# A change to a kernel

A Trainium2 kernel in raw Bass. Each change is traced through the code before it is run; then its result is given, and at the end why.

## The inputs

From the reference program:

~~~python
kernel_name = 'mk_metaformer_d1_conv_nchw512_r4_1ee51f'
~~~

The reference program's inputs, by name, type and shape:

~~~text
x: float32 [16, 128, 16, 16]
L0_conv_w_pw1: float32 [256, 128]
L0_conv_w_pw2: float32 [128, 256]
L0_conv_star_scale: float32 [1]
L0_conv_star_bias: float32 [1]
L0_conv_rw_fc1_w: float32 [64, 128, 1, 1]
L0_conv_rw_fc1_b: float32 [64]
L0_conv_rw_conv_w: float32 [64, 64, 1, 1]
L0_conv_rw_conv_b: float32 [64]
L0_conv_rw_fc2_w: float32 [1024, 64, 1, 1]
L0_conv_rw_fc2_b: float32 [1024]
L0_conv_sp_fc1_w: float32 [64, 128, 3, 3]
L0_conv_sp_fc1_b: float32 [64]
L0_conv_sp_fc2_w: float32 [1024, 64, 3, 3]
L0_conv_sp_fc2_b: float32 [1024]
L0_conv_complex_weights: float32 [16, 9, 4, 2]
L0_conv_spatial_weights: float32 [16, 16, 4]
L0_ffn_gate_w: float32 [8, 128]
L0_ffn_w1: float32 [8, 384, 128]
L0_ffn_w3: float32 [8, 384, 128]
L0_ffn_w2: float32 [8, 128, 384]
~~~

## The kernel

This version passes the check below. Parts that the changes do not touch are left out, as marked.

~~~python
from contextlib import ExitStack
import numpy as np
import concourse.bass as bass
from concourse import mybir
ALU = mybir.AluOpType
ACT = mybir.ActivationFunctionType
AX = mybir.AxisListType
F32 = mybir.dt.float32
F32R = mybir.dt.float32r
I32 = mybir.dt.int32
U32 = mybir.dt.uint32
F16 = mybir.dt.float16
ds = bass.ds
P = 128
DIM = 128
MED = 2 * DIM
NF = 4
SIZE = 16
FS = SIZE // 2 + 1
PIX = SIZE * SIZE
BATCH = 16
PAIRS = BATCH // 2
HALF = 64
TAPS = 9
PAD = SIZE + 2
NTOK = BATCH * PIX
TILES = NTOK // P
E = 8
HID = 384
HC = HID // P
SLOT_TILES = 2 * TILES + E
RUN_TILES = (2 * NTOK + E * (P - 1)) // P
BUFS = 8
AHEAD = 5
X_CHUNKS = (0, 1, 3, 5, PAIRS)
GROUPS = 4
GCOLS = 2 * TILES // GROUPS
EARLY = 4 * (PAIRS - 3)
LN_C_EPS = 1e-6
LN_T_EPS = 1e-5
def fourier_tables():
# ... lines 42 to 46 left out
    def at(ky, kx):
        return (ky % SIZE) * FS + kx
# ... lines 49 to 78 left out
    return (forward.transpose(1, 0, 2).astype(np.float32), inverse.transpose(1, 0, 2).astype(np.float32),
            np.ascontiguousarray(sel.astype(np.float32)))
def wait_done(eng, sem, count):
    if isinstance(count, int) and count <= 0:
        return
    eng.wait_ge(sem, count)
def wait_apart(eng, sem, count):
    if not isinstance(count, int):
        count = eng.to_reg(count)
        eng.wait_ge(sem, 1)
    wait_done(eng, sem, count)
def pair_loop(eng, step):
    step(0, 0)
    step(1, 1)
    with eng.Fori(1, PAIRS // 2 - 1) as n:
        for u in range(2):
            step(n * 2 + u, u)
    step(PAIRS - 2, 0)
    step(PAIRS - 1, 1)
def filter_loop(eng, step):
    for i in range(3):
        step(i, i % 2)
    with eng.Fori(1, PAIRS // 2 - 1) as n:
        for k in range(2):
            step(n * 2 + 1 + k, 1 - k)
    step(PAIRS - 1, 1)
def tile_loop(eng, step):
    for b in range(BUFS):
        step(b, b)
    with eng.Fori(1, SLOT_TILES // BUFS - 1) as n:
        for b in range(BUFS):
            step(n * BUFS + b, b)
    for b in range(RUN_TILES - (SLOT_TILES - BUFS)):
        step(SLOT_TILES - BUFS + b, b)
def first(i):
    return isinstance(i, int) and i == 0
def last(i, n):
    return isinstance(i, int) and i == n - 1
def deferred(i):
    return isinstance(i, int) and i >= PAIRS - 2
def flat(ap):
    return ap.rearrange("p a n -> p (a n)")
def metaformer(nc, io):
    with ExitStack() as ctx:
        def sb(name, shape, dt=F32):
            return ctx.enter_context(nc.sbuf_tensor(name, shape, dt))
        tn_dram = nc.dram_tensor("tn_dram", (NTOK, DIM), F32).ap()
        r_dram = nc.dram_tensor("r_dram", (2, 2, NF, PAIRS * 4 * P), F32).ap()
        y_dram = nc.dram_tensor("y_dram", (2 * NTOK + SLOT_TILES * P, DIM), F32).ap()
        ident = sb("ident", [P, P])
# ... lines 129 to 150 left out
        T = sb("T", [P, TILES, DIM])
# ... lines 152 to 155 left out
        tile_experts = sb("tile_experts", [1, SLOT_TILES // BUFS], I32)
# ... lines 157 to 160 left out
        xn = sb("xn", [P, 2, 4, DIM])
        xp = sb("xp", [P, 2, 2, PAD, PAD])
        xc = sb("xc", [P, 2, 512])
        s_all = sb("s_all", [P, PAIRS, SIZE, SIZE])
# ... lines 165 to 175 left out
        RS = sb("RS", [P, 2, 2, PAIRS, P], F32R)
# ... lines 177 to 182 left out
        with nc.sbuf_tensor("shared", [P, 7680], F32) as shared:
            pass
        sb("shared_low", [P, 7680 - E * HID])
        w3_hi = sb("w3_hi", [P, E * HID], F32R)
        rw2 = sb("rw2", [P, NF * MED])
        with nc.sbuf_tensor("star", [P, 2, PAIRS, 512], F32) as star, nc.sbuf_tensor("buf", [P, 8, 512], F32) as buf:
            pass
        w_lo = sb("w_lo", [P, 8192], F32R)
        nident = sb("nident", [P, P], F32R)
        xgt_hl = sb("xgt_hl", [P, 2, 2, P], F32R)
        relu_x, sq_x = buf[:, 0:2, :], buf[:, 2:4, :]
        fold = [[buf[:, 4 + 2 * u + e, :] for e in range(2)] for u in range(2)]
        vt_c = [[buf[:, 2 * u + m, :] for m in range(2)] for u in range(2)]
        tnt = [buf[:, 4, :], buf[:, 5, :]]
        sp2 = shared[:, 0:5 * NF * MED].rearrange("p (t n) -> p t n", t=5)
        sel, sel_b = spec[:, 0, PAIRS - 2:PAIRS, :], spec[0:SIZE * FS - P, 1, PAIRS - 2:PAIRS, :]
        def area(tensor, first_col):
            at = [first_col]
            def take(n):
                a = tensor[:, at[0]:at[0] + n]
                at[0] += n
                assert at[0] <= tensor.shape[1]
                return a
            return take
# ... lines 207 to 215 left out
        w2s = q(HC * E * DIM).rearrange("p (c n) -> p c n", c=HC)
# ... lines 217 to 234 left out
        hb = area(shared[:, :].bitcast(F16), 0)
        oh_s = [hb(P * GCOLS).rearrange("p (s n) -> p s n", n=GCOLS) for _ in range(2)]
        oh_j, oh_id = ([hb(SLOT_TILES * GCOLS).rearrange("p (j n) -> p j n", n=GCOLS) for _ in range(2)]
                       for _ in range(2))
        ff = area(shared[:, :], 0)
        xg, yo = ([ff(P) for _ in range(BUFS)] for _ in range(2))
        xgt = [[xgt_hl[:, u, h] for h in range(2)] for u in range(2)]
        silu, hid, hidt = ([ff(HID), ff(HID)] for _ in range(3))
        w1_hl = (RS[:].rearrange("p c g b m -> p (c g b m)")[:, 0:E * HID], w_lo[:, 0:E * HID])
        w3_hl = (w3_hi[:, :], w_lo[:, E * HID:2 * E * HID])
        w_chunks = [(n, c) for n in range(2) for c in range(E * HID // 512)]
        cc = area(star_area, 0)
        ya, yb = ([cc(512) for _ in range(PAIRS)] for _ in range(2))
        bank = [ctx.enter_context(nc.psum_tensor(f"bank{n}", [P, 512], F32)) for n in range(8)]
        ps_tr, ps_r, ps_pw, ps_x, ps_conv = bank[0], bank[1], bank[2:4], bank[4:6], bank[6:8]
        ps_w, ps_v, ps_y = bank[0:3], (bank[3:5], bank[5:7]), bank[7]
        ps_tot, ps_rank, ps_idx = bank[0], bank[1], bank[2]
        ps_lo = bank[3:7]
        p_x, p_y, p_h1, p_h3, p_ht = bank[0], bank[1], bank[2:4], bank[4:6], bank[6:8]
        S = {n: ctx.enter_context(nc.semaphore(n)) for n in (
            "ident_in consts_in tab_in x_in0 x_in1 x_in2 x_in3 route_in w1_in w3_in w2_in w_hi w_lo pad_zero coef_zero mhalf_set coef_ps "
            "coef_hi coef_lo coef_in a_stats a_aggr a_eps a_rstd a_norm a_tr a_xc a_xp a_pw a_conv a_rw1 a_relu_s "
            "a_relu_r a_rw2 a_rsum a_rows a_relu a_sq a_star a_fold a_dft a_spec r_cols r_full r_taps r_mm "
            "r_log r_max r_sub r_exp r_sum r_rec r_norm r_tr r_hi r_lo r_out0 r_out1 r_rows b_w b_sw b_p b_cross b_u b_y "
            "b_vt b_vts b_w2 b_t b_stats b_aggr b_eps b_rstd b_norm b_tn0 b_tn1 b_tr b_tnt "
# ... lines 260 to 262 left out
        S.update({f"{n}{b}": ctx.enter_context(nc.semaphore(f"{n}{b}")) for n in ("g_x", "y_out") for b in range(BUFS)})
        S.update({f"c_in{i}": ctx.enter_context(nc.semaphore(f"c_in{i}")) for i in range(PAIRS)})
        def star_at(j, i):
            return flat(star[:, j, ds(i, 1), :])
        def spec_at(lo, hi, e, i):
            return flat(spec[lo:hi, e, ds(i, 1), :])
        def tokens(i):
            return T[:, ds(i * 4, 4), :]
        CONSTS = 16 * 8
# ... lines 272 to 313 left out
            def store_tn(i, u):
                sp.wait_ge(S["b_norm"], i + 1)
                sp.dma_start(tn_dram[ds(i * (4 * P), 4 * P), :].rearrange("(p q) d -> p q d", p=P),
                             xn[:, u, :, :]).then_inc(S[f"b_tn{u}"], 16)
# ... lines 318 to 337 left out
        def _(pool):
# ... lines 339 to 344 left out
            def inv_std(aggr, added, done, eps, i, u):
                wait_apart(pool, S[aggr], i + 1)
                pool.tensor_scalar(var_eps[:, u, :], mv[:, u, :, 1], eps, None, ALU.add).then_inc(S[added], 1)
                wait_apart(pool, S[added], i + 1)
                pool.tensor_tensor(rstd[:, u, :], var_eps[:, u, :], mhalf[:, :], ALU.pow).then_inc(S[done], 1)
            def fold_rows(i, u):
                pool.wait_ge(S["a_star"], i * 2 + 2)
                wait_done(pool, S["a_dft"], i * 2 - 2)
                pool.tensor_tensor(fold[u][0], star_at(0, i), star_at(1, i), ALU.add).then_inc(S["a_fold"], 1)
                pool.tensor_tensor(fold[u][1], star_at(0, i), star_at(1, i), ALU.subtract)\
                    .then_inc(S["a_fold"], 1)
            def phase_a(i, u):
                if not deferred(i):
                    fold_rows(i, u)
                    inv_std("a_aggr", "a_eps", "a_rstd", LN_C_EPS, i + 2, u)
                if last(i, PAIRS):
                    fold_rows(PAIRS - 2, 0)
# ... lines 362 to 397 left out
            def spatial(i, u):
                for j in range(2):
                    pool.wait_ge(S["b_sw"], i * 2 + j + 1)
                    wait_done(pool, S["b_vt"], i * 2 - 2)
                    pool.tensor_tensor(u_c[u][j], star_at(j, i), sw_c[j], ALU.mult).then_inc(S["b_u"], 1)
            def spectral(i, u):
                for e in range(2):
                    pool.wait_ge(S["b_cross"], i * 2 + e + 1)
                    wait_done(pool, S["b_vt"], i * 2 - 2)
                    pool.tensor_tensor(y_c[u][e], prod[e], cross[e], ALU.add).then_inc(S["b_y"], 1)
            def phase_b(i, u):
                if not last(i, PAIRS):
                    spatial(i + 1, 1 - u)
                if not first(i):
                    inv_std("b_aggr", "b_eps", "b_rstd", LN_T_EPS, i - 1, 1 - u)
                if not last(i, PAIRS):
                    spectral(i + 1, 1 - u)
# ... lines 415 to 420 left out
            def gather(j):
                wait_done(pool, S["f_tr"], j - BUFS + 1)
                pool.indirect_dma_start(xg[j % BUFS], None, tn_dram, bass.IndirectOffsetOnAxis(
                    ap=idx_gather[:, j:j + 1], axis=0)).then_inc(S[f"g_x{j % BUFS}"], 16)
            def scatter(j):
                pool.wait_ge(S["f_ys"], j + 1)
                pool.indirect_dma_start(y_dram, bass.IndirectOffsetOnAxis(ap=idx_scatter[:, j:j + 1], axis=0),
                                        yo[j % BUFS], None).then_inc(S[f"y_out{j % BUFS}"], 16)
            pool.wait_ge(S["g_idx"], 1)
            for j in range(AHEAD):
                gather(j)
            for j in range(RUN_TILES):
                if j + AHEAD < RUN_TILES:
                    gather(j + AHEAD)
                if j == 2:
                    pool.wait_ge(S["s_idx"], 1)
                if j >= 2:
                    scatter(j - 2)
            for j in range(RUN_TILES - 2, RUN_TILES):
                scatter(j)
            for i in range(PAIRS):
                pool.wait_ge(S["c_weighed"], i + 1)
                tiles = T[:, 4 * i:4 * i + 4, :].rearrange("p t d -> p (t d)")
                pool.tensor_tensor(tiles, tiles, ya[i], ALU.add).then_inc(S["c_sum"], 1)
        @block.scalar
        def _(act):
            act.dma_start(ident[:, :], io["ident"]).then_inc(S["ident_in"], 16)
            act.dma_start(rw1[:, :], io["rw1"]).then_inc(S["consts_in"], 16)
            act.dma_start(star_sb[:, :], io["star_sb"].partition_broadcast(P)).then_inc(S["consts_in"], 16)
# ... lines 450 to 456 left out
            def image(i, u):
                act.wait_ge(S["a_tr"], i + 1)
                wait_done(act, S["a_rw1"], i - 1)
                act.activation(xc[:, u, :], ps_tr[:, :], ACT.Copy).then_inc(S["a_xc"], 1)
                wait_done(act, S["a_conv"], i - 1)
                act.activation(xp[:, u, :, 1:SIZE + 1, 1:SIZE + 1],
                               ps_tr[:, :].rearrange("p (g a b) -> p g a b", g=2, a=SIZE), ACT.Copy)\
                    .then_inc(S["a_xp"], 1)
            def star_relu(i):
                for j in range(2):
                    act.wait_ge(S["a_pw"], i * 2 + j + 1)
                    wait_done(act, S["a_sq"], i * 2 + j - 1)
                    act.activation(relu_x[:, j, :], ps_pw[j][:, :], ACT.Relu).then_inc(S["a_relu"], 1)
            def star_square(i):
                for j in range(2):
                    act.wait_ge(S["a_relu"], i * 2 + j + 1)
                    wait_done(act, S["a_star"], i * 2 + j - 1)
                    act.activation(sq_x[:, j, :], relu_x[:, j, :], ACT.Square).then_inc(S["a_sq"], 1)
            def phase_a(i, u):
# ... lines 476 to 489 left out
                act.activation(r2[:, :], ps_r[:, 0:PIX], ACT.Relu, bias=route1_b[:, 2:3],
                               accum_out=rsum[:, ds(i, 1)]).then_inc(S["a_rsum"], 1)
            act.wait_ge(S["pad_zero"], 1)
            image(0, 0)
# ... lines 494 to 496 left out
            act.activation(coef_hl[:, 0, 0:4 * P], ps_x[0][0:NF, :], ACT.Copy).then_inc(S["coef_hi"], 1)
            act.activation(coef_hl[:, 0, 4 * P:4 * P + PIX], sw_rows[:, :], ACT.Copy).then_inc(S["coef_hi"], 1)
            act.wait_ge(S["r_sub"], 1)
            lg_flat = lg[:].rearrange("p s f c b -> p (s f c b)")
# ... lines 501 to 506 left out
            def spatial(i):
                for j in range(2):
                    act.wait_ge(S["b_w"], i * 6 + j + 1)
                    wait_done(act, S["b_u"], i * 2 + j - 1)
                    act.activation(sw_c[j], ps_w[j][:, :], ACT.Copy).then_inc(S["b_sw"], 1)
            def branch_copy(i, u, m):
                act.wait_ge(S["b_vt"], i * 2 + m + 1)
                wait_done(act, S["b_w2"], i - 1)
                act.activation(vt_c[u][m], ps_v[u][m][:, :], ACT.Copy).then_inc(S["b_vts"], 1)
            def gate_copy(i, u):
                act.wait_ge(S["b_tr"], i + 1)
                wait_done(act, S["b_gate"], i - 1)
                act.activation(tnt[u], ps_v[1 - u][0][:, :], ACT.Copy).then_inc(S["b_tnt"], 1)
            def phase_b(i, u):
                if not last(i, PAIRS):
                    spatial(i + 1)
                branch_copy(i, u, 0)
                if not isinstance(i, int) or 2 <= i < PAIRS - 1:
                    gate_copy(i - 2, u)
                branch_copy(i, u, 1)
            spatial(0)
            filter_loop(act, phase_b)
            def weight_high(n):
                act.wait_ge(S[("w1_in", "w3_in")[n]], 16)
                act.wait_ge(S["b_w"], 6 * PAIRS)
                if n == 1:
                    act.wait_ge(S["b_vt"], 2 * PAIRS)
                act.activation((w1_hl, w3_hl)[n][0], (w1s, w3s)[n], ACT.Copy).then_inc(S["w_hi"], 1)
            def weight_low(k):
                n, c = w_chunks[k]
                act.wait_ge(S["w_dif"], k + 1)
                act.activation((w1_hl, w3_hl)[n][1][:, c * 512:(c + 1) * 512], ps_lo[k % 4][:, :], ACT.Copy)\
                    .then_inc(S["w_lo"], 1)
            act.activation(nident[:, :], ident[:, :], ACT.Copy, scale=-1.0).then_inc(S["w_neg"], 1)
            weight_high(0)
            gate_copy(PAIRS - 3, 1)
# ... lines 543 to 545 left out
            for k in range(4):
                weight_low(k)
            act.wait_ge(S["q_ready"], 1)
            act.activation(q_exp, q_diff, ACT.Exp).then_inc(S["q_exp_done"], 1)
            for k in range(4, len(w_chunks)):
                weight_low(k)
            def x_high(j, u):
                act.wait_ge(S["f_tr"], j + 1)
                wait_done(act, S["f_h"], j - 1)
                act.activation(xgt[u][0], p_x[:, 0:P], ACT.Copy).then_inc(S["f_xh"], 1)
            def hidden_copy(j, u):
                act.wait_ge(S["f_ht"], j + 1)
                wait_done(act, S["f_y"], j - 1)
                act.activation(hidt[u], p_ht[u][:, 0:HID], ACT.Copy).then_inc(S["f_hts"], 1)
            def step(j, u):
                if not last(j, RUN_TILES):
                    x_high(j + 1, 1 - u)
                act.wait_ge(S["f_h"], j + 1)
                wait_done(act, S["f_act"], j - 1)
                act.activation(silu[u], p_h1[u][:, 0:HID], ACT.Silu).then_inc(S["f_silu"], 1)
                if not first(j):
                    hidden_copy(j - 1, 1 - u)
            x_high(0, 0)
            tile_loop(act, lambda j, b: step(j, b % 2))
            hidden_copy(RUN_TILES - 1, (RUN_TILES - 1) % 2)
            def weigh(i):
                act.wait_ge(S[f"c_in{i}"], 32)
                for t in range(4):
                    cols = slice(t * DIM, (t + 1) * DIM)
                    op = act.activation(ya[i][:, cols], ya[i][:, cols], ACT.Copy,
                                        scale=mix[:, 0, 4 * i + t:4 * i + t + 1])
                op.then_inc(S["c_weighed"], 1)
# ... lines 578 to 587 left out
        def _(pe):
            pe.wait_ge(S["ident_in"], 16)
            def transposes(i, u):
                pe.wait_ge(S["a_norm"], i + 1)
                wait_done(pe, S["a_xp"], i)
                for t in range(4):
                    mm = pe.transpose(ps_tr[:, t * P:(t + 1) * P], xn[:, u, t, :], ident[:, :])
                mm.then_inc(S["a_tr"], 1)
            def star_matmul(i, u):
                pe.wait_ge(S["a_xc"], i + 1)
                for j in range(2):
                    wait_done(pe, S["a_relu"], i * 2 + j - 1)
                    for g in range(2):
                        mm = pe.matmul(ps_pw[j][:, g * MED:(g + 1) * MED],
                                       xc[:, u, (2 * g + j) * P:(2 * g + j + 1) * P], wp1[:, :], start=True, stop=True)
                    mm.then_inc(S["a_pw"], 1)
            def forward(i, u):
                for e in range(2):
                    pe.wait_ge(S["a_fold"], i * 2 + e + 1)
                    wait_done(pe, S["a_spec"], i * 2 + e - 1)
                    pe.matmul(ps_x[e][:, :], fwd[:, e, :], fold[u][e], start=True, stop=True).then_inc(S["a_dft"], 1)
            def phase_a(i, u):
# ... lines 610 to 615 left out
                for t in range(TAPS):
                    for g in range(2):
                        mm = pe.matmul(ps_conv[u][HALF * g:HALF * g + HALF, 0:PIX], sp1[:, t, :],
                                       xp[:, u, g, t // 3:t // 3 + SIZE, t % 3:t % 3 + SIZE],
                                       start=(t == 0), stop=(t == TAPS - 1))
                mm.then_inc(S["a_conv"], 1)
                wait_done(pe, S["a_rsum"], i)
                for g in range(2):
# ... lines 624 to 668 left out
            def filters(i, order):
                free = ((("b_cross", i * 2 - 1),), (("b_p", i * 2),), (("b_cross", i * 2),),
                        (("b_sw", i * 2 + 1),), (("b_sw", i * 2 + 2),), (("b_p", i * 2 + 1),))
                for n in order:
                    for name, count in free[n]:
                        wait_done(pe, S[name], count)
                    pe.matmul(ps_w[n % 3][:, :], coef[:, ring[n], :],
                              RS[:, :, :, ds(i, 1), :].rearrange("r c g b m -> r g c (b m)"), start=True, stop=True)\
                        .then_inc(S["b_w"], 1)
# ... lines 678 to 697 left out
            def project(i, u):
                pe.wait_ge(S["b_vts"], i * 2 + 2)
                wait_done(pe, S["b_t"], i)
                for t in range(4):
                    for m in range(2):
                        mm = pe.matmul(ps_y[:, t * P:(t + 1) * P], vt_c[u][m][:, t * P:(t + 1) * P], wp2[:, m, :],
                                       start=(m == 0), stop=(m == 1))
                mm.then_inc(S["b_w2"], 1)
            def turn_tokens(i, u):
                pe.wait_ge(S["b_norm"], i + 1)
                wait_done(pe, S["b_vts"], min(2 * PAIRS, i * 2 + 4) if isinstance(i, int) else i * 2 + 4)
                for t in range(4):
                    mm = pe.transpose(ps_v[1 - u][0][:, t * P:(t + 1) * P], xn[:, u, t, :], ident[:, :])
                mm.then_inc(S["b_tr"], 1)
            def gating(i, u):
                pe.wait_ge(S["b_tnt"], i + 1)
                for t in range(4):
                    mm = pe.matmul(ps_v[1 - u][1][:, t * P:(t + 1) * P], tnt[u][:, t * P:(t + 1) * P], gate[:, :],
                                   start=True, stop=True)
                mm.then_inc(S["b_gate"], 1)
            def phase_b(i, u):
                lagging = not isinstance(i, int) or 2 <= i < PAIRS - 1
# ... lines 720 to 741 left out
            def weight_rest(k):
                n, c = w_chunks[k]
                cols = slice(c * 512, (c + 1) * 512)
                pe.wait_ge(S["w_hi"], n + 1)
                wait_done(pe, S["w_lo"], k - 3)
                pe.matmul(ps_lo[k % 4][:, :], ident[:, :], (w1s, w3s)[n][:, cols], start=True, stop=False)
                pe.matmul(ps_lo[k % 4][:, :], nident[:, :], (w1_hl, w3_hl)[n][0][:, cols], start=False, stop=True)\
                    .then_inc(S["w_dif"], 1)
# ... lines 750 to 760 left out
            for g in range(GROUPS):
                pe.wait_ge(S["q_oh_ready"], g + 1)
                for n in range(GCOLS):
                    mm = pe.matmul(ps_idx[:, g * SLOT_TILES:(g + 1) * SLOT_TILES], oh_s[g % 2][:, :, n],
                                   oh_id[g % 2][:, :, n], start=(n == 0), stop=(n == GCOLS - 1))
                mm.then_inc(S["q_oh_used"], 1)
            def transpose_x(j, b):
                pe.wait_ge(S[f"g_x{b}"], (j - b) * (16 // BUFS) + 16)
                wait_done(pe, S["f_xt"], j)
                pe.transpose(p_x[:, 0:P], xg[b], ident[:, :]).then_inc(S["f_tr"], 1)
            def turn(j, u):
                pe.wait_ge(S["f_act"], j + 1)
                wait_done(pe, S["f_hts"], j - 1)
                for c in range(HC):
                    mm = pe.transpose(p_ht[u][:, c * P:(c + 1) * P], hid[u][:, c * P:(c + 1) * P], ident[:, :])
                mm.then_inc(S["f_ht"], 1)
            def down(j, u, e):
                pe.wait_ge(S["f_hts"], j + 1)
                wait_done(pe, S["f_ys"], j)
                for c in range(HC):
                    mm = pe.matmul(p_y[:, 0:DIM], hidt[u][:, c * P:(c + 1) * P], w2s[:, c, ds(e * DIM, DIM)],
                                   start=(c == 0), stop=(c == HC - 1))
                mm.then_inc(S["f_y"], 1)
            def step(j, b):
                u = b % 2
                if not last(j, RUN_TILES):
                    transpose_x(j + 1, (b + 1) % BUFS)
                if b == 0:
                    word = pe.snap(word_reg, min_val=0, max_val=E ** (BUFS + 2) - 1)
                    held[:] = [(word // E ** k) % E for k in range(BUFS + 2)]
                cols = ds(held[b] * HID, HID)
                pe.wait_ge(S["f_xt"], j + 1)
                wait_done(pe, S["f_act"], j - 1)
                for n, (xs, ws) in enumerate(((0, 0), (0, 1), (1, 0))):
                    for psum, w_hl in ((p_h1[u], w1_hl), (p_h3[u], w3_hl)):
                        mm = pe.matmul(psum[:, 0:HID], xgt[u][xs], w_hl[ws][:, cols], start=(n == 0), stop=(n == 2))
                mm.then_inc(S["f_h"], 1)
                if b == 2 and (not isinstance(j, int) or j + BUFS < RUN_TILES):
                    pe.reg_load(word_reg, tile_experts[0:1, ds((j - b) // BUFS + 1, 1)])
                if not first(j):
                    turn(j - 1, 1 - u)
                if not isinstance(j, int) or j >= 2:
                    down(j - 2, u, held[b - 2])
            held = []
            word_reg = pe.alloc_register("tile_experts_word")
            transpose_x(0, 0)
            pe.wait_ge(S["w_hi"], 2)
            pe.wait_ge(S["w_lo"], len(w_chunks))
            pe.wait_ge(S["w2_in"], 16)
            pe.wait_ge(S["q_tables"], 1)
            pe.reg_load(word_reg, tile_experts[0:1, 0:1])
            tile_loop(pe, step)
            turn(RUN_TILES - 1, (RUN_TILES - 1) % 2)
            for j in range(RUN_TILES - 2, RUN_TILES):
                down(j, j % 2, held[j % BUFS])
        @block.vector
        def _(dve):
            def stats(ph, i, u):
                for t in range(4):
                    op = dve.bn_stats(st6[:, u, t, :], flat(T[:, ds(i * 4 + t, 1), :]))
                op.then_inc(S[ph + "_stats"], 1)
                wait_apart(dve, S[ph + "_stats"], i + 1)
                for t in range(4):
                    op = dve.bn_aggr(mv[:, u, t, :], st6[:, u, t, :])
                op.then_inc(S[ph + "_aggr"], 1)
            def normalise(ph, i, u):
                dve.wait_ge(S[ph + "_rstd"], i + 1)
                for t in range(4):
                    op = dve.tensor_scalar(xn[:, u, t, :], flat(T[:, ds(i * 4 + t, 1), :]), mv[:, u, t, 0:1],
                                           rstd[:, u, t:t + 1], ALU.subtract, ALU.mult)
                op.then_inc(S[ph + "_norm"], 1)
            def star_scale(i):
                for j in range(2):
                    dve.wait_ge(S["a_sq"], i * 2 + j + 1)
                    dve.tensor_scalar(star_at(j, i), sq_x[:, j, :], star_s, star_b, ALU.mult, ALU.add)\
                        .then_inc(S["a_star"], 1)
            def spectrum_copy(i):
                for e in range(2):
                    dve.wait_ge(S["a_dft"], i * 2 + e + 1)
                    dve.tensor_copy(spec_at(0, P, e, i), ps_x[e][:, :]).then_inc(S["a_spec"], 1)
# ... lines 841 to 866 left out
            dve.wait_ge(S["a_rows"], PAIRS)
            dve.tensor_tensor(rows[:, 0], rows[:, 1], s_all[:, :, :, SIZE - 1], ALU.subtract).then_inc(S["r_cols"], 1)
            dve.tensor_tensor(rows[:, 2], rows[:, 1], s_all[:, :, :, 0], ALU.subtract).then_inc(S["r_cols"], 1)
            dve.wait_ge(S["r_cols"], 2)
# ... lines 871 to 919 left out
            def filter_products(i, e):
                n_p, n_s = (2, 3) if e == 0 else (4, 5)
                dve.wait_ge(S["b_w"], i * 6 + n_p + 1)
                wait_done(dve, S["b_y"], i * 2 + e - 1)
                dve.tensor_tensor(prod[e], spec_at(0, P, e, i), ps_w[n_p % 3][:, :], ALU.mult)\
                    .then_inc(S["b_p"], 1)
                dve.wait_ge(S["b_w"], i * 6 + n_s + 1)
                dve.tensor_tensor(cross[e][0:64], spec_at(64, P, e, i), ps_w[n_s % 3][0:64, :], ALU.mult)
                dve.tensor_tensor(cross[e][64:P], spec_at(0, 64, e, i), ps_w[n_s % 3][64:P, :], ALU.mult)\
                    .then_inc(S["b_cross"], 1)
            def residual(i, u):
                dve.wait_ge(S["b_w2"], i + 1)
                dve.tensor_tensor(tokens(i), tokens(i), ps_y[:, :].rearrange("p (t d) -> p t d", t=4), ALU.add)\
                    .then_inc(S["b_t"], 1)
                wait_apart(dve, S["b_t"], i + 1)
                stats("b", i, u)
            def normalise_tokens(i, u):
                wait_done(dve, S[f"b_tn{u}"], i * 8 - 8 * u)
                wait_done(dve, S["b_tr"], i - 1)
                normalise("b", i, u)
            def logit_copy(i, u):
                dve.wait_ge(S["b_gate"], i + 1)
                dve.tensor_copy(logits[:, ds(i * 4, 4), :],
                                ps_v[1 - u][1][:, :].rearrange("p (t e) -> p t e", t=4)[:, :, 0:E])\
                    .then_inc(S["b_logit"], 1)
            done = [0]
            def then(op):
                done[0] += 1
                op.then_inc(S["q_dve"], 1)
                dve.wait_ge(S["q_dve"], done[0])
            def by_tile(a):
                return a.rearrange("p (t e) -> p t e", e=E)
            def over_experts(a, n):
                return a.unsqueeze(2).to_broadcast([P, n, E])
            def top_two(t0, t1):
                n = t1 - t0
                def part(a):
                    return by_tile(a)[:, t0:t1]
# ... lines 958 to 994 left out
            top_two(EARLY, TILES)
            dve.tensor_tensor(q_diff, q_m[1], q_m[0], ALU.subtract).then_inc(S["q_ready"], 1)
            dve.tensor_tensor(q_cnt.bitcast(F16)[:, 0:TILES * E], q_oh[0], q_oh[1], ALU.add).then_inc(S["q_ready"], 1)
            dve.wait_ge(S["q_count"], 2)
# ... lines 999 to 1022 left out
            for g in range(GROUPS):
                u, cols = g % 2, slice(g * GCOLS, (g + 1) * GCOLS)
                wait_done(dve, S["q_oh_used"], g - 1)
                dve.tensor_tensor(oh_j[u], tile_row, q_high[:, cols].unsqueeze(1).to_broadcast(
                    [P, SLOT_TILES, GCOLS]), ALU.is_equal).then_inc(S["q_oh_tile"], 1)
                dve.tensor_tensor(oh_s[u], slot_row, q_low[:, cols].unsqueeze(1).to_broadcast(
                    [P, P, GCOLS]), ALU.is_equal)
                dve.wait_ge(S["q_oh_tile"], g + 1)
                dve.tensor_tensor(oh_id[u], oh_j[u], id_row.unsqueeze(1).to_broadcast(
                    [P, SLOT_TILES, GCOLS]), ALU.mult).then_inc(S["q_oh_ready"], 1)
            dve.wait_ge(S["q_exp_done"], 1)
            then(dve.tensor_scalar(q_den, q_exp, 1.0, None, ALU.add))
# ... lines 1035 to 1037 left out
            by_group = ps_idx[:, 0:GROUPS * SLOT_TILES]
            then(dve.scalar_tensor_tensor(out=q_ids, in0=by_group, scalar=0.0, in1=q_offset, op0=ALU.is_gt, op1=ALU.mult))
            then(dve.tensor_tensor(q_ids, q_ids, by_group, ALU.add))
            then(dve.tensor_reduce(q_v, q_ids.rearrange("p (g j) -> p j g", g=GROUPS), AX.X, ALU.add))
            then(dve.tensor_scalar(idx_tokens[:, :], q_v, -1.0, 0.0, ALU.add, ALU.max))
            dve.tensor_scalar(idx_gather[:, :], idx_tokens[:, :], NTOK - 1, None, ALU.bitwise_and).then_inc(S["g_idx"], 1)
            def x_low(j, u):
                dve.wait_ge(S["f_xh"], j + 1)
                wait_done(dve, S["f_h"], j - 1)
                dve.tensor_tensor(xgt[u][1], p_x[:, 0:P], xgt[u][0].bitcast(F32), ALU.subtract).then_inc(S["f_xt"], 1)
            def y_copy(j, b):
                dve.wait_ge(S["f_y"], j + 1)
                wait_done(dve, S[f"y_out{b}"], (j - b) * (16 // BUFS))
                dve.tensor_copy(yo[b], p_y[:, 0:DIM]).then_inc(S["f_ys"], 1)
            def step(j, b):
                u = b % 2
                if not last(j, RUN_TILES):
                    x_low(j + 1, 1 - u)
                if not isinstance(j, int) or j >= 3:
                    y_copy(j - 3, (b - 3) % BUFS)
                dve.wait_ge(S["f_silu"], j + 1)
                wait_done(dve, S["f_ht"], j - 1)
                dve.tensor_tensor(hid[u], silu[u], p_h3[u][:, 0:HID], ALU.mult).then_inc(S["f_act"], 1)
            then(dve.tensor_tensor(q_jcmp.rearrange("p (e j) -> p e j", e=E), q_jtok.rearrange("p (e j) -> p e j", e=E),
                                   q_pend.unsqueeze(2).to_broadcast([P, E, SLOT_TILES]), ALU.is_ge))
            then(dve.tensor_reduce(q_inv, q_jcmp.rearrange("p (e j) -> p j e", e=E), AX.X, ALU.add))
            then(dve.scalar_tensor_tensor(out=q_digit[0:1, :], in0=q_inv[0:1, :], scalar=float(E - 1),
                                          in1=q_power[0:1, :], op0=ALU.min, op1=ALU.mult))
            then(dve.tensor_reduce(q_wordf[0:1, :], q_digit[0:1, :].rearrange("p (n b) -> p n b", b=BUFS),
# ... lines 1067 to 1072 left out
            dve.tensor_tensor(tile_experts[0:1, 1:words], tile_experts[0:1, 1:words], q_word[0:1, 1:words],
                              ALU.bitwise_or).then_inc(S["q_tables"], 1)
            then(dve.tensor_scalar(q_inv, q_v, 0.0, None, ALU.is_equal))
            then(dve.tensor_tensor(q_inv, q_inv, q_trash, ALU.mult))
            then(dve.tensor_tensor(q_v, q_v, q_inv, ALU.add))
            dve.tensor_scalar(idx_scatter[:, :], q_v, -1.0, None, ALU.add).then_inc(S["s_idx"], 1)
            x_low(0, 0)
            tile_loop(dve, step)
            for j in range(RUN_TILES - 3, RUN_TILES):
                y_copy(j, j % BUFS)
            for i in range(PAIRS):
                dve.wait_ge(S[f"c_in{i}"], 32)
                dve.wait_ge(S["c_sum"], i + 1)
                for t in range(4):
                    tile = T[:, 4 * i + t, :]
                    op = dve.scalar_tensor_tensor(out=tile, in0=yb[i][:, t * DIM:(t + 1) * DIM],
# ... lines 1089 to 1091 left out
def layouts(x, L0_conv_w_pw1, L0_conv_w_pw2, L0_conv_star_scale, L0_conv_star_bias, L0_conv_rw_fc1_w,
# ... lines 1093 to 1099 left out
    return {
# ... lines 1101 to 1107 left out
        "route1_b": c(np.tile(np.stack([L0_conv_sp_fc1_b, L0_conv_rw_fc1_b, L0_conv_rw_conv_b], axis=1), (2, 1))),
# ... lines 1109 to 1122 left out
def kernel(**inputs):
    import concourse.bacc as bacc
    from concourse.bass_utils import run_bass_kernel_spmd
    arrays = layouts(**{k: np.asarray(a) for k, a in inputs.items()})
    nc = bacc.Bacc("TRN2", target_bir_lowering=False, num_devices=1)
    io = {k: nc.dram_tensor(f"in_{k}", a.shape, mybir.dt.from_np(a.dtype), kind="ExternalInput").ap()
          for k, a in arrays.items()}
    io["out"] = nc.dram_tensor("out", (NTOK, DIM), F32, kind="ExternalOutput").ap()
    metaformer(nc, io)
    r = run_bass_kernel_spmd(nc, [{f"in_{k}": a for k, a in arrays.items()}], core_ids=[0])
    out = r.results[0]["out"].reshape(PAIRS, P, 4, DIM).transpose(0, 2, 1, 3)
    return np.ascontiguousarray(out.reshape(BATCH, SIZE, SIZE, DIM).transpose(0, 3, 1, 2))
~~~

## The check

Each version is built for the chip and then run in the instruction-level simulator with its race detector on. The run must end, and the outputs must be finite and agree with the reference within bounds. A version can fail by a data race, a semaphore race, a deadlock, NaN or inf, wrong values, a read of memory that it has not written, or a refusal by the build. The simulator fills memory that was never written with NaN and refuses most reads of bytes that still belong to an earlier tile.

## Change 1, to the kernel above

~~~diff
--- before.py
+++ after.py
@@ -31,7 +31,9 @@
 SLOT_TILES = 2 * TILES + E
 RUN_TILES = (2 * NTOK + E * (P - 1)) // P
 BUFS = 8
-AHEAD = 5
+AHEAD = 7
+DEEP = 4
+X_LEAD, TURN_LAG, DOWN_LAG = 2, 2, 4
 X_CHUNKS = (0, 1, 3, 5, PAIRS)
 GROUPS = 4
 GCOLS = 2 * TILES // GROUPS
@@ -102,14 +104,6 @@
         for k in range(2):
             step(n * 2 + 1 + k, 1 - k)
     step(PAIRS - 1, 1)
-def tile_loop(eng, step):
-    for b in range(BUFS):
-        step(b, b)
-    with eng.Fori(1, SLOT_TILES // BUFS - 1) as n:
-        for b in range(BUFS):
-            step(n * BUFS + b, b)
-    for b in range(RUN_TILES - (SLOT_TILES - BUFS)):
-        step(SLOT_TILES - BUFS + b, b)
 def first(i):
     return isinstance(i, int) and i == 0
 def last(i, n):
@@ -189,7 +183,7 @@
             pass
         w_lo = sb("w_lo", [P, 8192], F32R)
         nident = sb("nident", [P, P], F32R)
-        xgt_hl = sb("xgt_hl", [P, 2, 2, P], F32R)
+        xgt_hl = sb("xgt_hl", [P, DEEP, 2, P], F32R)
         relu_x, sq_x = buf[:, 0:2, :], buf[:, 2:4, :]
         fold = [[buf[:, 4 + 2 * u + e, :] for e in range(2)] for u in range(2)]
         vt_c = [[buf[:, 2 * u + m, :] for m in range(2)] for u in range(2)]
@@ -238,8 +232,12 @@
                        for _ in range(2))
         ff = area(shared[:, :], 0)
         xg, yo = ([ff(P) for _ in range(BUFS)] for _ in range(2))
-        xgt = [[xgt_hl[:, u, h] for h in range(2)] for u in range(2)]
-        silu, hid, hidt = ([ff(HID), ff(HID)] for _ in range(3))
+        xgt = [[xgt_hl[:, u, h] for h in range(2)] for u in range(DEEP)]
+        xn_left = area(xn[:].rearrange("p u t d -> p (u t d)"), 0)
+        half_left = area(s_all[:].rearrange("p b h w -> p (b h w)"), 0)
+        silu = [ff(HID), ff(HID), half_left(HID), half_left(HID)]
+        hid = [ff(HID), ff(HID), xn_left(HID), xn_left(HID)]
+        hidt = [ff(HID), ff(HID), half_left(HID), half_left(HID)]
         w1_hl = (RS[:].rearrange("p c g b m -> p (c g b m)")[:, 0:E * HID], w_lo[:, 0:E * HID])
         w3_hl = (w3_hi[:, :], w_lo[:, E * HID:2 * E * HID])
         w_chunks = [(n, c) for n in range(2) for c in range(E * HID // 512)]
@@ -429,15 +427,13 @@
             pool.wait_ge(S["g_idx"], 1)
             for j in range(AHEAD):
                 gather(j)
-            for j in range(RUN_TILES):
+            for j in range(RUN_TILES + DOWN_LAG):
                 if j + AHEAD < RUN_TILES:
                     gather(j + AHEAD)
-                if j == 2:
+                if j == DOWN_LAG:
                     pool.wait_ge(S["s_idx"], 1)
-                if j >= 2:
-                    scatter(j - 2)
-            for j in range(RUN_TILES - 2, RUN_TILES):
-                scatter(j)
+                if j >= DOWN_LAG:
+                    scatter(j - DOWN_LAG)
             for i in range(PAIRS):
                 pool.wait_ge(S["c_weighed"], i + 1)
                 tiles = T[:, 4 * i:4 * i + 4, :].rearrange("p t d -> p (t d)")
@@ -549,25 +545,27 @@
             act.activation(q_exp, q_diff, ACT.Exp).then_inc(S["q_exp_done"], 1)
             for k in range(4, len(w_chunks)):
                 weight_low(k)
-            def x_high(j, u):
+            def x_high(j):
                 act.wait_ge(S["f_tr"], j + 1)
-                wait_done(act, S["f_h"], j - 1)
-                act.activation(xgt[u][0], p_x[:, 0:P], ACT.Copy).then_inc(S["f_xh"], 1)
-            def hidden_copy(j, u):
+                wait_done(act, S["f_h"], j - DEEP + 1)
+                act.activation(xgt[j % DEEP][0], p_x[:, 0:P], ACT.Copy).then_inc(S["f_xh"], 1)
+            def gated(j):
+                act.wait_ge(S["f_h"], j + 1)
+                wait_done(act, S["f_act"], j - DEEP + 1)
+                act.activation(silu[j % DEEP], p_h1[j % 2][:, 0:HID], ACT.Silu).then_inc(S["f_silu"], 1)
+            def hidden_copy(j):
                 act.wait_ge(S["f_ht"], j + 1)
-                wait_done(act, S["f_y"], j - 1)
-                act.activation(hidt[u], p_ht[u][:, 0:HID], ACT.Copy).then_inc(S["f_hts"], 1)
-            def step(j, u):
-                if not last(j, RUN_TILES):
-                    x_high(j + 1, 1 - u)
-                act.wait_ge(S["f_h"], j + 1)
-                wait_done(act, S["f_act"], j - 1)
-                act.activation(silu[u], p_h1[u][:, 0:HID], ACT.Silu).then_inc(S["f_silu"], 1)
-                if not first(j):
-                    hidden_copy(j - 1, 1 - u)
-            x_high(0, 0)
-            tile_loop(act, lambda j, b: step(j, b % 2))
-            hidden_copy(RUN_TILES - 1, (RUN_TILES - 1) % 2)
+                wait_done(act, S["f_y"], j - DEEP + 1)
+                act.activation(hidt[j % DEEP], p_ht[j % 2][:, 0:HID], ACT.Copy).then_inc(S["f_hts"], 1)
+            for j in range(X_LEAD):
+                x_high(j)
+            for j in range(RUN_TILES + TURN_LAG):
+                if j + X_LEAD < RUN_TILES:
+                    x_high(j + X_LEAD)
+                if j < RUN_TILES:
+                    gated(j)
+                if j >= TURN_LAG:
+                    hidden_copy(j - TURN_LAG)
             def weigh(i):
                 act.wait_ge(S[f"c_in{i}"], 32)
                 for t in range(4):
@@ -764,55 +762,55 @@
                     mm = pe.matmul(ps_idx[:, g * SLOT_TILES:(g + 1) * SLOT_TILES], oh_s[g % 2][:, :, n],
                                    oh_id[g % 2][:, :, n], start=(n == 0), stop=(n == GCOLS - 1))
                 mm.then_inc(S["q_oh_used"], 1)
-            def transpose_x(j, b):
-                pe.wait_ge(S[f"g_x{b}"], (j - b) * (16 // BUFS) + 16)
+            def transpose_x(j):
+                pe.wait_ge(S[f"g_x{j % BUFS}"], 16 * (j // BUFS + 1))
                 wait_done(pe, S["f_xt"], j)
-                pe.transpose(p_x[:, 0:P], xg[b], ident[:, :]).then_inc(S["f_tr"], 1)
-            def turn(j, u):
+                pe.transpose(p_x[:, 0:P], xg[j % BUFS], ident[:, :]).then_inc(S["f_tr"], 1)
+            def turn(j):
                 pe.wait_ge(S["f_act"], j + 1)
                 wait_done(pe, S["f_hts"], j - 1)
                 for c in range(HC):
-                    mm = pe.transpose(p_ht[u][:, c * P:(c + 1) * P], hid[u][:, c * P:(c + 1) * P], ident[:, :])
+                    mm = pe.transpose(p_ht[j % 2][:, c * P:(c + 1) * P], hid[j % DEEP][:, c * P:(c + 1) * P], ident[:, :])
                 mm.then_inc(S["f_ht"], 1)
-            def down(j, u, e):
+            def down(j):
                 pe.wait_ge(S["f_hts"], j + 1)
                 wait_done(pe, S["f_ys"], j)
                 for c in range(HC):
-                    mm = pe.matmul(p_y[:, 0:DIM], hidt[u][:, c * P:(c + 1) * P], w2s[:, c, ds(e * DIM, DIM)],
+                    mm = pe.matmul(p_y[:, 0:DIM], hidt[j % DEEP][:, c * P:(c + 1) * P],
+                                   w2s[:, c, ds(expert.pop(j) * DIM if c == HC - 1 else expert[j] * DIM, DIM)],
                                    start=(c == 0), stop=(c == HC - 1))
                 mm.then_inc(S["f_y"], 1)
-            def step(j, b):
-                u = b % 2
-                if not last(j, RUN_TILES):
-                    transpose_x(j + 1, (b + 1) % BUFS)
-                if b == 0:
+            def hidden(j):
+                if j % BUFS == 0:
                     word = pe.snap(word_reg, min_val=0, max_val=E ** (BUFS + 2) - 1)
-                    held[:] = [(word // E ** k) % E for k in range(BUFS + 2)]
-                cols = ds(held[b] * HID, HID)
+                    expert.update({j + k: (word // E ** k) % E for k in range(BUFS)})
+                cols = ds(expert[j] * HID, HID)
                 pe.wait_ge(S["f_xt"], j + 1)
                 wait_done(pe, S["f_act"], j - 1)
                 for n, (xs, ws) in enumerate(((0, 0), (0, 1), (1, 0))):
-                    for psum, w_hl in ((p_h1[u], w1_hl), (p_h3[u], w3_hl)):
-                        mm = pe.matmul(psum[:, 0:HID], xgt[u][xs], w_hl[ws][:, cols], start=(n == 0), stop=(n == 2))
+                    for h, w_hl in ((p_h1[j % 2], w1_hl), (p_h3[j % 2], w3_hl)):
+                        mm = pe.matmul(h[:, 0:HID], xgt[j % DEEP][xs], w_hl[ws][:, cols], start=(n == 0), stop=(n == 2))
                 mm.then_inc(S["f_h"], 1)
-                if b == 2 and (not isinstance(j, int) or j + BUFS < RUN_TILES):
-                    pe.reg_load(word_reg, tile_experts[0:1, ds((j - b) // BUFS + 1, 1)])
-                if not first(j):
-                    turn(j - 1, 1 - u)
-                if not isinstance(j, int) or j >= 2:
-                    down(j - 2, u, held[b - 2])
-            held = []
+                if j % BUFS == 2 and j + BUFS < RUN_TILES:
+                    pe.reg_load(word_reg, tile_experts[0:1, j // BUFS + 1:j // BUFS + 2])
+            expert = {}
             word_reg = pe.alloc_register("tile_experts_word")
-            transpose_x(0, 0)
+            for j in range(X_LEAD):
+                transpose_x(j)
             pe.wait_ge(S["w_hi"], 2)
             pe.wait_ge(S["w_lo"], len(w_chunks))
             pe.wait_ge(S["w2_in"], 16)
             pe.wait_ge(S["q_tables"], 1)
             pe.reg_load(word_reg, tile_experts[0:1, 0:1])
-            tile_loop(pe, step)
-            turn(RUN_TILES - 1, (RUN_TILES - 1) % 2)
-            for j in range(RUN_TILES - 2, RUN_TILES):
-                down(j, j % 2, held[j % BUFS])
+            for j in range(RUN_TILES + DOWN_LAG):
+                if j + X_LEAD < RUN_TILES:
+                    transpose_x(j + X_LEAD)
+                if j < RUN_TILES:
+                    hidden(j)
+                if TURN_LAG <= j < RUN_TILES + TURN_LAG:
+                    turn(j - TURN_LAG)
+                if j >= DOWN_LAG:
+                    down(j - DOWN_LAG)
         @block.vector
         def _(dve):
             def stats(ph, i, u):
@@ -1041,23 +1039,19 @@
             then(dve.tensor_reduce(q_v, q_ids.rearrange("p (g j) -> p j g", g=GROUPS), AX.X, ALU.add))
             then(dve.tensor_scalar(idx_tokens[:, :], q_v, -1.0, 0.0, ALU.add, ALU.max))
             dve.tensor_scalar(idx_gather[:, :], idx_tokens[:, :], NTOK - 1, None, ALU.bitwise_and).then_inc(S["g_idx"], 1)
-            def x_low(j, u):
+            def x_low(j):
                 dve.wait_ge(S["f_xh"], j + 1)
-                wait_done(dve, S["f_h"], j - 1)
-                dve.tensor_tensor(xgt[u][1], p_x[:, 0:P], xgt[u][0].bitcast(F32), ALU.subtract).then_inc(S["f_xt"], 1)
-            def y_copy(j, b):
+                wait_done(dve, S["f_h"], j - DEEP + 1)
+                dve.tensor_tensor(xgt[j % DEEP][1], p_x[:, 0:P], xgt[j % DEEP][0].bitcast(F32), ALU.subtract)\
+                    .then_inc(S["f_xt"], 1)
+            def gate_product(j):
+                dve.wait_ge(S["f_silu"], j + 1)
+                wait_done(dve, S["f_ht"], j - DEEP + 1)
+                dve.tensor_tensor(hid[j % DEEP], silu[j % DEEP], p_h3[j % 2][:, 0:HID], ALU.mult).then_inc(S["f_act"], 1)
+            def y_copy(j):
                 dve.wait_ge(S["f_y"], j + 1)
-                wait_done(dve, S[f"y_out{b}"], (j - b) * (16 // BUFS))
-                dve.tensor_copy(yo[b], p_y[:, 0:DIM]).then_inc(S["f_ys"], 1)
-            def step(j, b):
-                u = b % 2
-                if not last(j, RUN_TILES):
-                    x_low(j + 1, 1 - u)
-                if not isinstance(j, int) or j >= 3:
-                    y_copy(j - 3, (b - 3) % BUFS)
-                dve.wait_ge(S["f_silu"], j + 1)
-                wait_done(dve, S["f_ht"], j - 1)
-                dve.tensor_tensor(hid[u], silu[u], p_h3[u][:, 0:HID], ALU.mult).then_inc(S["f_act"], 1)
+                wait_done(dve, S[f"y_out{j % BUFS}"], 16 * (j // BUFS))
+                dve.tensor_copy(yo[j % BUFS], p_y[:, 0:DIM]).then_inc(S["f_ys"], 1)
             then(dve.tensor_tensor(q_jcmp.rearrange("p (e j) -> p e j", e=E), q_jtok.rearrange("p (e j) -> p e j", e=E),
                                    q_pend.unsqueeze(2).to_broadcast([P, E, SLOT_TILES]), ALU.is_ge))
             then(dve.tensor_reduce(q_inv, q_jcmp.rearrange("p (e j) -> p j e", e=E), AX.X, ALU.add))
@@ -1076,10 +1070,15 @@
             then(dve.tensor_tensor(q_inv, q_inv, q_trash, ALU.mult))
             then(dve.tensor_tensor(q_v, q_v, q_inv, ALU.add))
             dve.tensor_scalar(idx_scatter[:, :], q_v, -1.0, None, ALU.add).then_inc(S["s_idx"], 1)
-            x_low(0, 0)
-            tile_loop(dve, step)
-            for j in range(RUN_TILES - 3, RUN_TILES):
-                y_copy(j, j % BUFS)
+            for j in range(X_LEAD):
+                x_low(j)
+            for j in range(RUN_TILES + DOWN_LAG):
+                if j + X_LEAD < RUN_TILES:
+                    x_low(j + X_LEAD)
+                if j < RUN_TILES:
+                    gate_product(j)
+                if j >= DOWN_LAG:
+                    y_copy(j - DOWN_LAG)
             for i in range(PAIRS):
                 dve.wait_ge(S[f"c_in{i}"], 32)
                 dve.wait_ge(S["c_sum"], i + 1)
~~~

### Trace

1. The hunks, in order.
- Constants: `AHEAD` 5 to 7, `DEEP = 4`, leads and lags 2, 2, 4. `tile_loop` is removed, so all 71 tiles are unrolled (`RUN_TILES` = (8192 + 1016) // 128 = 71).
- `xgt_hl` goes from 2 to 4 slots, adding 2·2·128·4 = 2048 bytes a partition.
- `silu`, `hidt` slots 2 and 3 alias `s_all`; `hid` slots 2 and 3 alias `xn`.
- Pool: gathers run 7 ahead on `xg`/`g_x`, and scatters lag by 4.
- ScalarE: `x_high`, `gated`, `hidden_copy` use slot `j % 4` and wait for `j - 3`.
- TensorE: `p_x`, `p_y`, `p_h1/p_h3/p_ht[j % 2]` keep their banks; the dictionary `expert` replaces `held`.
- VectorE: `x_low`, `gate_product`, `y_copy` are reordered, and `y_copy` lags by 4.

2. Shapes and legality. `xn` flattens to 1024 columns and `xn_left` takes 768. `s_all` flattens to 2048 and `half_left` takes 4·384 = 1536. Both asserts hold. All are fp32 SBUF tiles starting at partition 0, legal as engine outputs and as TensorE operands. The allocation list is partly left out, so the SBUF total cannot be formed; the growth is 2 KiB.

3. Is `xn` free when `gate_product(2)` first writes `hid[2]`? Its last readers are the `turn_tokens` transposes and the `store_tn` DMA.
- The transposes: `gate_product(2)` waits `f_silu >= 3`, which follows `f_h >= 3`. That count comes from matmuls issued after every `turn_tokens`. The Trainium skill's page "PSUM — Partial Sum Buffer" states that matmuls start and complete in program order, so this read is finished.
- The DMA: `normalise_tokens` waits `b_tn{u} >= i * 8 - 8 * u`, which covers only the store two pairs back. The last two stores (pairs 6 and 7) are not covered on VectorE.
- `gather(0)` reads `tn_dram`, which those stores write, so the passing version must order the gathers after them. The Pool lines just before `gather` (415 to 420) are left out. `hid[2]` is written after `g_x2`, `f_tr`, `f_xh`, `f_xt`, `f_h` and `f_silu`, so it lies downstream of a completed gather. The printed lines show no unordered pair, though the wait on `b_tn` is not among them.

4. `s_all` as `silu[2:4]` and `hidt[2:4]`. The printed readers under that name are the VectorE `r_cols` subtractions, closed by `dve.wait_ge(S["r_cols"], 2)`. Other uses sit in left-out lines. `gated(2)` follows `f_h >= 3`, which follows `f_xt >= 3`, a VectorE increment issued after that wait. Every alias is written in full (384 columns) before `gate_product`, `turn` or `down` reads it.

5. `p_x`, a single bank. `transpose_x(j)` waits `f_xt >= j`, meaning `x_low(j-1)` has finished, which itself followed `x_high(j-1)`. `x_low(j)` waits `f_xh >= j + 1`, so the ScalarE and VectorE reads never overlap. Prologue: `transpose_x(0)`, `x_high(0)`, `x_low(0)`, then `transpose_x(1)` with `f_xt >= 1`. Bank 0 has one user at a time.

6. Four-slot reuse.
- `xgt`: `x_high(4)` waits `f_h >= 1`, so `hidden(0)` has read slot 0. `x_low(0)` also read `xgt[0][0]`, and `hidden(0)` waited for it. `x_high(70)` waits 67, which is `hidden(66)`, slot 2.
- `silu`: `gated(4)` waits `f_act >= 1`, from `gate_product(0)`.
- `hid`: `gate_product(4)` waits `f_ht >= 1`, from `turn(0)`.
- `hidt`: `hidden_copy(4)` waits `f_y >= 1`, from `down(0)`.
Each count names exactly the tile four back.

7. Two-bank reuse. `hidden(j)` waits `f_act >= j - 1`, so `gate_product(j-2)` has read `p_h3`, and it followed `gated(j-2)`, the reader of `p_h1`. `turn(j)` waits `f_hts >= j - 1`, from `hidden_copy(j-2)`. `down(j)` waits `f_ys >= j`, from `y_copy(j-1)`. All of these banks are released before rewriting.

8. Can the new orders deadlock? Write iteration t on each engine.
- TensorE t: `transpose_x(t+2)` needs `x_low(t+1)` (VectorE t−1). `hidden(t)` needs VectorE t−2. `turn(t-2)` needs `gate_product(t-2)` and `hidden_copy(t-4)` (ScalarE t−2). `down(t-4)` needs `hidden_copy(t-4)` and `y_copy(t-5)` (end of VectorE t−1).
- ScalarE t needs `transpose_x(t+2)`, `hidden(t)`, `turn(t-2)` from TensorE t, plus `down(t-6)` from TensorE t−2.
- VectorE t needs ScalarE t, `down(t-4)` from TensorE t, and `scatter(t-12)` from Pool t−8.
- Pool t: `gather(t+7)` waits `f_tr >= t`, from TensorE t−3. `scatter(t-4)` needs the end of VectorE t. `transpose_x(t+2)` needs `gather(t+2)` from Pool t−5.
TensorE depends only on earlier iterations, so no cycle forms. At the tail, TensorE and VectorE run to t = 74 (`down(70)`, `y_copy(70)`) and ScalarE to t = 72 (`hidden_copy(70)`). Each counter reaches 71.

9. DMA semaphores. `gather(8)` is issued at t = 1 and waits `f_tr >= 1`. So `xg[0]` has been read and `g_x0` had reached 16 before the second increment can start. `transpose_x(8)` waits 16·2 = 32, and `transpose_x(70)` waits 144 on `g_x6`. `y_copy(8)` waits `y_out0 >= 16`, and `scatter(8)` follows `f_ys >= 9`. Each semaphore has one DMA in flight, so no wait can be met early. `s_idx` is awaited at t = 4, before `scatter(0)`.

10. Expert words. Reloads occur at j = 2, 10, …, 58 (58 + 8 = 66 < 71), fetching words 1 to 8; j = 66 is skipped. `hidden(8n)` snaps word n. `down(j)` pops keys up to 70, and key 71 is never used.
- Can a reload at j = 10 spoil a digit still needed? The old `down(j - 2, u, held[b - 2])` with b = 0 or 1 took digits 8 and 9 of the new word, which carry the previous tiles' experts. The new code keeps `expert[4..7]` from word 0 until t = 8 to 11, after `word_reg` has been rewritten twice.
- These entries are expressions of the snapped `word`, not of `word_reg`. The old step already used `held[3..7]` after its reload at b = 2, so a snapped value is independent of later reloads. Digit k still belongs to tile 8n + k.
- How many registers are live? Up to two snapped words beside `word_reg`, twelve digits, and their products, with nine words unrolled. How many registers TensorE has, the Trainium skill does not say. The `pop` frees each entry after its last use.

11. Removed waits. The old prologues and epilogues carried only the waits inside the helper functions, and all of those remain. `w_hi`, `w_lo`, `w2_in` and `q_tables` still precede `hidden(0)`. The arithmetic per tile is unchanged.

12. Weighing. The printed lines show no race, cycle, or wrong index. The riskiest new access is the write of `hid[2]` over `xn` against the last `store_tn`. It is closed by `dve.wait_ge(S["f_silu"], j + 1)`, which chains back to a completed gather of `tn_dram`. The remaining risks are refusals at build, first for TensorE registers and then for the extra 2048 bytes; the printed lines prove neither. The forecast is a pass.

Verdict before the run: it passes the check (chance of passing: 62 in 100).

### Result

The version passed the check. It also gave the right result on a Trainium2 chip.

## Why change 1 passed

A near version failed with a data race:

~~~text
PsumBankConflict: PSUM bank conflict (core 0): PE WRITE(psum) and the earlier Activation READ(psum) both use PSUM bank 0, partitions 0-31, and nothing orders them: the earlier instruction is Activation instruction #140 and engine PE is only synchronized with Activation instructions through #135.
Prior Instruction I-1392 : ACT Activation wait:S[f_tr]>=1 out=[dt.float32r@xgt_hl_set:[[1024, 128], [1, 128]]] in=[dt.float32@psum_set:[[4096, 128], [1, 128]], 0, 1, 0] func=ActivationFunctionType.Copy  update:S[f_xh]++1
[cut]
~~~

From that version to this one (the hunks that bear on the fault; 2 others are left out):

~~~diff
--- before.py
+++ after.py
@@ -244,13 +244,10 @@
         cc = area(star_area, 0)
         ya, yb = ([cc(512) for _ in range(PAIRS)] for _ in range(2))
-        psum = ctx.enter_context(nc.psum_tensor("psum", [P, 8, 512], F32))
-        bank = [psum[:, n, :] for n in range(8)]
+        bank = [ctx.enter_context(nc.psum_tensor(f"bank{n}", [P, 512], F32)) for n in range(8)]
         ps_tr, ps_r, ps_pw, ps_x, ps_conv = bank[0], bank[1], bank[2:4], bank[4:6], bank[6:8]
         ps_w, ps_v, ps_y = bank[0:3], (bank[3:5], bank[5:7]), bank[7]
         ps_tot, ps_rank, ps_idx = bank[0], bank[1], bank[2]
         ps_lo = bank[3:7]
-        p_x, p_y = ([bank[n][:, s * P:(s + 1) * P] for s in range(DEEP)] for n in range(2))
-        p_h1, p_h3 = ([bank[n + u][:, 0:HID] for u in range(3)] for n in (2, 5))
-        p_ht = [psum[:, n:n + 3, HID:512] for n in (2, 5)]
+        p_x, p_y, p_h1, p_h3, p_ht = bank[0], bank[1], bank[2:4], bank[4:6], bank[6:8]
         S = {n: ctx.enter_context(nc.semaphore(n)) for n in (
             "ident_in consts_in tab_in x_in0 x_in1 x_in2 x_in3 route_in w1_in w3_in w2_in w_hi w_lo pad_zero coef_zero mhalf_set coef_ps "
@@ -552,14 +549,13 @@
                 act.wait_ge(S["f_tr"], j + 1)
                 wait_done(act, S["f_h"], j - DEEP + 1)
-                act.activation(xgt[j % DEEP][0], p_x[j % DEEP], ACT.Copy).then_inc(S["f_xh"], 1)
+                act.activation(xgt[j % DEEP][0], p_x[:, 0:P], ACT.Copy).then_inc(S["f_xh"], 1)
             def gated(j):
                 act.wait_ge(S["f_h"], j + 1)
                 wait_done(act, S["f_act"], j - DEEP + 1)
-                act.activation(silu[j % DEEP], p_h1[j % 3], ACT.Silu).then_inc(S["f_silu"], 1)
+                act.activation(silu[j % DEEP], p_h1[j % 2][:, 0:HID], ACT.Silu).then_inc(S["f_silu"], 1)
             def hidden_copy(j):
                 act.wait_ge(S["f_ht"], j + 1)
                 wait_done(act, S["f_y"], j - DEEP + 1)
-                act.activation(hidt[j % DEEP].rearrange("p (c n) -> p c n", c=HC), p_ht[j % 2], ACT.Copy)\
-                    .then_inc(S["f_hts"], 1)
+                act.activation(hidt[j % DEEP], p_ht[j % 2][:, 0:HID], ACT.Copy).then_inc(S["f_hts"], 1)
             for j in range(X_LEAD):
                 x_high(j)
@@ -769,17 +765,17 @@
             def transpose_x(j):
                 pe.wait_ge(S[f"g_x{j % BUFS}"], 16 * (j // BUFS + 1))
-                wait_done(pe, S["f_xt"], j - DEEP + 1)
-                pe.transpose(p_x[j % DEEP], xg[j % BUFS], ident[:, :]).then_inc(S["f_tr"], 1)
+                wait_done(pe, S["f_xt"], j)
+                pe.transpose(p_x[:, 0:P], xg[j % BUFS], ident[:, :]).then_inc(S["f_tr"], 1)
             def turn(j):
                 pe.wait_ge(S["f_act"], j + 1)
                 wait_done(pe, S["f_hts"], j - 1)
                 for c in range(HC):
-                    mm = pe.transpose(p_ht[j % 2][:, c, :], hid[j % DEEP][:, c * P:(c + 1) * P], ident[:, :])
+                    mm = pe.transpose(p_ht[j % 2][:, c * P:(c + 1) * P], hid[j % DEEP][:, c * P:(c + 1) * P], ident[:, :])
                 mm.then_inc(S["f_ht"], 1)
             def down(j):
                 pe.wait_ge(S["f_hts"], j + 1)
-                wait_done(pe, S["f_ys"], j - DEEP + 1)
+                wait_done(pe, S["f_ys"], j)
                 for c in range(HC):
-                    mm = pe.matmul(p_y[j % DEEP], hidt[j % DEEP][:, c * P:(c + 1) * P],
+                    mm = pe.matmul(p_y[:, 0:DIM], hidt[j % DEEP][:, c * P:(c + 1) * P],
                                    w2s[:, c, ds(expert.pop(j) * DIM if c == HC - 1 else expert[j] * DIM, DIM)],
                                    start=(c == 0), stop=(c == HC - 1))
~~~

The change deepens the SBUF slots to `DEEP = 4` but leaves `p_x` as one PSUM bank. The easy break was to loosen the bank's wait along with the slot waits. The deciding rule is in the Trainium skill's page "PSUM — Partial Sum Buffer": two engines on one bank and 32-partition quadrant collide even at disjoint columns. The message applies the same rule by naming a bank and partitions, not bytes.

The protecting line is `wait_done(pe, S["f_xt"], j)` in `transpose_x`, kept from the original kernel. `f_xt >= j` means `x_low(j-1)` has finished, and that instruction waited `f_xh >= j`, so `x_high(j-1)` has finished too. Both readers have left bank 0 before TensorE writes it.

The near version cut bank 0 into four 128-column slices and waited `j - DEEP + 1`. For `transpose_x(1)` that count is −2, and `wait_done` emits no wait. The message's earlier instruction I-1392 waits `f_tr >= 1` and increments `f_xh`, so it is `x_high(0)` reading bank 0. The TensorE write is cut from the message; it is likely `transpose_x(1)`, writing columns 128 to 255. The near version slices `p_y` and loosens the `f_ys` wait in the same way; a conflict there is not run. This version keeps `wait_done(pe, S["f_ys"], j)`.

The trace in hindsight. Step 5 decided it: it tied `transpose_x(j)` to `f_xt >= j` and ran the prologue where the near version failed.

Step 10 is false in part: "until t = 8 to 11, after `word_reg` has been rewritten twice". The reloads fall at j = 2 and j = 10, so `down(4)` and `down(5)` at t = 8 and 9 follow one rewrite; only `down(6)` and `down(7)` follow two. The conclusion stands.

Step 12 pairs the wrong slot with "the last `store_tn`". `hid[2]` covers columns 0 to 383 of the flattened `xn`, all in half u = 0, which the store of pair 6 reads. The last store, of pair 7, reads half u = 1, columns 512 to 1023, and only `hid[3]` (columns 384 to 767) reaches them. `gate_product(3)` comes later on the same chain of waits, so the argument carries over.

Step 3 inferred a wait on `b_tn` in left-out lines, step 4 left the unseen `s_all` readers open, and step 10 said that `pop` frees each entry without showing that the registers suffice. The result settles the doubts over registers and the 2048 bytes, since it built, and the race detector reported nothing on either alias.

To carry over. When a change deepens a pipeline's SBUF slots, check each PSUM buffer separately: the TensorE write must be ordered after the last reader of the same bank and 32-partition quadrants, whatever the columns, because column slices of one bank are not independent slots. Compute the wait count on the first trips, where a count of zero or less emits no wait.
